# A change to a kernel

A Trainium2 kernel in raw Bass. Each change is traced through the code before it is run; then its result is given, and at the end why.

## The inputs

From the reference program:

~~~python
kernel_name = 'mk_seq_preln_d2_jaxref_r4_179e84'
~~~

The reference program's inputs, by name, type and shape:

~~~text
L0_attn_x: float32 [2, 4096, 512]
L0_attn_norm_w: float32 [512]
L0_attn_norm_b: float32 [512]
L0_attn_x_proj_w: float32 [256, 512]
L0_attn_dt_proj_w: float32 [512, 128]
L0_attn_dt_proj_b: float32 [512]
L0_attn_A_log: float32 [512, 64]
L0_attn_D_param: float32 [512]
L0_attn_out_proj_w: float32 [512, 512]
L0_ffn_router_w: float32 [512, 8]
L0_ffn_expert_w: float32 [8, 512, 512]
L0_ffn_expert_b: float32 [8, 512]
L1_attn_ln_scale: float32 [512]
L1_attn_ln_bias: float32 [512]
L1_attn_Wx: float32 [512, 512]
L1_attn_Ww: float32 [512, 512]
L1_attn_bw: float32 [512]
L1_attn_Wk: float32 [512, 512]
L1_attn_Wv: float32 [512, 512]
L1_attn_Wr: float32 [512, 512]
L1_attn_Wo: float32 [512, 512]
L1_ffn_ln_gamma: float32 [512]
L1_ffn_ln_beta: float32 [512]
L1_ffn_spline_bases: float32 [64, 8, 16]
L1_ffn_spline_slopes: float32 [64, 8, 16]
L1_ffn_output_scale: float32 [64]
~~~

## The kernel

This version passes the check below. Parts that the changes do not touch are left out, as marked.

~~~python
from contextlib import ExitStack
import concourse.bass as bass
from concourse import mybir
ALU = mybir.AluOpType
ACT = mybir.ActivationFunctionType
AX = mybir.AxisListType
F32 = mybir.dt.float32
P = 128
T = 512
EPS = 1e-5
SUB = 8
HEADS = 8
class Count:
    def __init__(self, sem, per):
        self.sem, self.per, self.n, self.item = sem, per, 0, 0
    def start(self, eng):
        eng.sem_inc(self.sem, 2 * self.per)
# ... lines 18 to 25 left out
    def link(self, eng, ins):
        self.inc(ins)
        eng.wait_ge(self.sem, (self.item + 2) * self.per + self.n)
    def wait(self, eng, item, n):
        eng.wait_ge(self.sem, (item + 2) * self.per + n)
    def wait_freed(self, eng, item):
        eng.wait_ge(self.sem, (item + 1) * self.per)
    def wait_before(self, eng, item):
        eng.wait_ge(self.sem, (item + 2) * self.per)
    def wait_all(self, eng, item):
        eng.wait_ge(self.sem, (item + 3) * self.per)
def skewed(eng, items, pieces):
    def turn(m, par, ahead=True, behind=True):
# ... lines 39 to 46 left out
    if items > 2:
        with eng.Fori(0, items // 2 - 1) as m:
            turn(m, 0)
            turn(m, 1)
    turn(items // 2 - 1, 0)
    turn(items // 2 - 1, 1, ahead=False)
def staggered(eng, items, pieces):
    def turn(m, par, most=2):
# ... lines 55 to 57 left out
    for before in (2, 1):
# ... lines 59 to 61 left out
    if items > 2:
        with eng.Fori(0, items // 2 - 1) as m:
            turn(m, 0)
            turn(m, 1)
    turn(items // 2 - 1, 0, 1)
    turn(items // 2 - 1, 1, 0)
def in_turn(eng, items, only):
    with eng.Fori(0, items // 2) as m:
        for par in range(2):
# ... lines 71 to 73 left out
def hold(eng, ticks):
    eng.sem_inc(ticks, 1)
def norm_dve(dve, ticks, cnt, roots, item, root_n, out, x, st, mv, ve, r0, rr, tmp, tiles):
# ... lines 77 to 79 left out
    hold(dve, ticks)
# ... lines 81 to 85 left out
    cnt.link(dve, dve.tensor_tensor(tmp, r0, r0, ALU.mult))
    cnt.link(dve, dve.tensor_tensor(tmp, tmp, ve, ALU.mult))
    cnt.link(dve, dve.tensor_scalar(tmp, tmp, -0.5, 1.5, ALU.mult, ALU.add))
    cnt.link(dve, dve.tensor_tensor(rr, r0, tmp, ALU.mult))
    for j in range(tiles):
        last = dve.tensor_scalar(out[:, j, :], x[:, j, :], mv[:, j, 0:1], rr[:, j:j + 1], ALU.subtract, ALU.mult)
# ... lines 92 to 95 left out
def pre_phase(nc, NCH, D, x_d, xp_d, dtw_d, nw_d, nb_d, dtb_d, ident_d, dt_s, vr_s, z_s, bc_s, br_s):
    Q = D // P
    J = T // P
    with ExitStack() as ctx:
        sb = lambda n, s: ctx.enter_context(nc.sbuf_tensor("pre_" + n, s, F32))
        ps = lambda n, s: ctx.enter_context(nc.psum_tensor("pre_" + n, s, F32))
        sem = lambda n: ctx.enter_context(nc.semaphore("pre_" + n))
        tp = ps("tp", [P, 2, Q, T])
        x = sb("x", [P, 2, J, D]); z = sb("z", [P, 2, J, D]); zh = sb("zh", [P, 2, J, D])
        zt = sb("zt", [P, 2, Q, T]); znt = sb("znt", [P, 2, Q, T])
        dl = sb("dl", [P, T]); bc = sb("bc", [P, 2, T])
        xb = sb("xb", [P, 2, Q, T]); ab = sb("ab", [P, 2, Q, T]); dt = sb("dt", [P, 2, Q, T]); v = sb("v", [P, 2, Q, T])
# ... lines 108 to 128 left out
        def _(sp):
# ... lines 130 to 136 left out
            def store(c, par, half):
                proj_steps.wait(sp, c, Q + 2)
                sp.dma_start(z_s[c], zt[:, par]).then_inc(outs[par], 16)
                sp.dma_start(bc_s[c], bc[:, par]).then_inc(outs[par], 16)
# ... lines 141 to 156 left out
        def _(dve):
# ... lines 158 to 178 left out
            def softplus(c, par, half):
                act_steps.wait_all(dve, c)
                proj_steps.link(dve, dve.scalar_tensor_tensor(out=dt[:, par], in0=xb[:, par], scalar=0.0, in1=ab[:, par], op0=ALU.max, op1=ALU.add))
                proj_steps.inc(dve.tensor_tensor(v[:, par], dt[:, par], znt[:, par], ALU.mult))
            skewed(dve, NCH, [(0, turned), (1, first_norm), (0, copies), (1, second_norm), (0, softplus)])
        @block.scalar
        def _(act):
            act_steps.start(act)
            act.wait_ge(consts, 96)
            row_copies.start(act)
            act.sem_inc(rows_out, 32)
            def columns(c, par, half):
                act_steps.begin(c)
                proj_steps.wait_freed(act, c)
                pe_steps.wait(act, c, 1)
                for q in range(Q):
                    act_steps.inc(act.activation(znt[:, par, q, :], tp[:, par, q, :], ACT.Identity, bias=nb[:, q:q + 1], scale=nw[:, q:q + 1]))
                for q in range(Q):
                    pe_steps.wait(act, c, 5 + q)
                    act_steps.inc(act.activation(xb[:, par, q, :], tp[:, par, q, :], ACT.Identity, bias=dtb[:, q:q + 1]))
            def rows(c, par, half):
                row_copies.begin(c)
                act.wait_ge(rows_out, (c + 1) * 32)
                row_turns.wait(act, c, 1)
                row_copies.inc(act.copy(br[:].rearrange("p j n -> p (j n)"), tp[:, par, 0, :]))
                for j in (1, 2, 3, 0):
                    row_turns.wait(act, c, 2 + (j - 1) % J)
                    row_copies.inc(act.copy(vr[:, j, :], tp[:, par, j, :]))
                row_copies.wait_all(act, c)
                act.dma_start(br_v[c], br[:]).then_inc(rows_out, 16)
                act.dma_start(vr_v[c], vr[:]).then_inc(rows_out, 16)
            def exponents(c, par, half):
                act_steps.wait(act, c, 2 * Q)
                act_steps.link(act, act.activation(ab[:, par], xb[:, par], ACT.Abs))
                act_steps.link(act, act.activation(ab[:, par], ab[:, par], ACT.Exp, scale=-1.0))
                act_steps.inc(act.activation(ab[:, par], ab[:, par], ACT.Ln, bias=1.0))
            skewed(act, NCH, [(1, columns), (0, rows), (1, exponents)])
            act.wait_ge(rows_out, (NCH + 1) * 32)
        @block.tensor
        def _(pe):
            pe_steps.start(pe)
            row_turns.start(pe)
            pe.wait_ge(consts, 96)
            def work(c, par, half):
                pe_steps.begin(c)
                norm_steps.wait_all(pe, c)
                act_steps.wait_freed(pe, c)
                row_copies.wait_freed(pe, c)
                def turn(src, free):
                    for q in range(Q):
                        free(q)
                        for j in range(J):
                            mm = pe.transpose(tp[:, par, q, j * P:(j + 1) * P], src[:, par, j, q * P:(q + 1) * P], ident[:])
                    pe_steps.inc(mm)
                proj_steps.wait_freed(pe, c)
                turn(zh, lambda q: None)
                turn(z, lambda q: act_steps.wait(pe, c, q + 1))
                proj_steps.wait(pe, c, Q)
                for i in range(2):
                    for q in range(Q):
                        mm = pe.matmul(tp[:, par, i, :], xp[:, q, i * P:(i + 1) * P], znt[:, par, q, :], start=(q == 0), stop=(q == Q - 1))
                    pe_steps.inc(mm)
                proj_steps.wait(pe, c, Q + 2)
                for q in range(Q):
                    pe_steps.inc(pe.matmul(tp[:, par, q, :], dtw[:, q * P:(q + 1) * P], dl[:], start=True, stop=True))
            def turn_rows(c, par, half):
                row_turns.begin(c)
                act_steps.wait_all(pe, c)
                proj_steps.wait_all(pe, c)
                for j in range(J):
                    mm = pe.transpose(tp[:, par, 0, j * P:(j + 1) * P], bc[:, par, j * P:(j + 1) * P], ident[:])
                row_turns.inc(mm)
                for j in (1, 2, 3, 0):
                    if j == 0:
                        row_copies.wait(pe, c, 1)
                    for q in range(Q):
                        mm = pe.transpose(tp[:, par, j, q * P:(q + 1) * P], v[:, par, q, j * P:(j + 1) * P], ident[:])
                    row_turns.inc(mm)
            skewed(pe, NCH, [(1, work), (0, turn_rows)])
def scan_phase(nc, B, L, a_log, d_diag, ident_d, half_ident_d, dt_s, vr_s, z_s, bc_s, br_s, y_s):
    NS = a_log.shape[2]
    Q = a_log.shape[1]
    KC = L // T
    NCH = B * KC
    HP = P // 2
    G, K = 2, T // P
# ... lines 265 to 270 stand in the diff
        sem = lambda n: ctx.enter_context(nc.semaphore("scan_" + n))
        y_ps = ps("y", [P, Q, T])
        u_ps = ps("u", [P, 2, G, T // G, 2])
        dt = sb("dt", [P, 2, Q, T]); v = sb("v", [P, 2, K, Q, P]); z = sb("z", [P, 2, Q, T]); bt = sb("bt", [P, 2, K, NS])
        dg = sb("dg", [P, 2, K, HP, 2])
        a = sb("a", [P, Q, 2, T]); h = sb("h", [P, Q, 2, T]); hc = sb("hc", [P, Q, 2, T])
        cb = sb("cb", [P, B * NS, P]); yo = sb("yo", [P, Q, T])
        carry = sb("carry", [P, Q, NS]); into = sb("into", [P, NCH]); onward = sb("onward", [P, NCH])
        alog = sb("alog", [P, Q, NS]); aexp = sb("aexp", [P, Q, NS]); aneg = sb("aneg", [P, Q, NS])
# ... lines 280 to 286 stand in the diff
        h_ready = sem("h_ready")
        hc_ready = sem("hc_ready")
        hc_used = sem("hc_used")
        saved = sem("saved")
        y_copied = sem("y_copied")
        ticks = {e: sem("ticks_" + e) for e in ("pool", "act")}
        v_view = vr_s.rearrange("(c g k p) d -> c g p k d", g=G, k=K, p=HP)
# ... lines 294 to 306 stand in the diff
                sp.dma_start(dst[:], src).then_inc(consts, 16)
            def load(c, par):
                sp.wait_ge(dg_ready, (c + 1) * PAIRS)
                for g in range(G):
                    sp.dma_start(bt[g * HP:(g + 1) * HP, par], b_view[c, g, :, :, 0:NS]).then_inc(bt_in[par], 16)
                sp.wait_ge(a_ready, (c + 1) * PER)
                sp.dma_start(dt[:, par], dt_s[c]).then_inc(dt_in[par], 16)
                sp.wait_ge(u_ready, (c + 1) * PER)
                for g in range(G):
                    sp.dma_start(v[g * HP:(g + 1) * HP, par].rearrange("p k q d -> p k (q d)"), v_view[c, g]).then_inc(v_in[par], 16)
# ... lines 317 to 346 stand in the diff
            act.sem_inc(dg_ready, 2 * PAIRS)
            act.sem_inc(saved, 2)
            act.sem_inc(y_out, 16)
            act.wait_ge(consts, 64)
            act.activation(aexp[:], alog[:], ACT.Exp).then_inc(aneg_ready, 1)
            act.wait_ge(aneg_ready, 1)
            act.mul(aneg[:], aexp[:], -1.0).then_inc(aneg_ready, 1)
            act.wait_ge(aneg_ready, 2)
            act.wait_ge(filled, 7)
            def diagonals(par, first, buf, pieces):
                for k, n in pieces:
                    last = act.activation(dg[:, buf, k, :, n], half[:], ACT.Identity, scale=bt[:, par, k, bass.ds(first + n, 1)])
                return last
            def copy_out(c):
                act.wait_ge(y_out, (c + 1) * 16)
                act.wait_ge(hc_used, c * PER + Q)
                for j in range(K):
                    act.copy(yo[:, j, :], y_ps[:, j, :]).then_inc(y_copied, 1)
                act.wait_ge(y_copied, (c + 1) * K)
                act.dma_start(y_view[c], yo[:]).then_inc(y_out, 16)
            def chunk(c, par, p, last):
                act.wait_ge(dt_in[par], (p + 1) * 16)
                def save(i, keep, q0, first):
                    act.wait_ge(h_ready, i + Q + 1)
                    hold(act, ticks["act"])
                    act.activation(carry[:, q0:q0 + 2, bass.ds(first, 2)], h[:, q0:q0 + 2, :, T - 1], ACT.Identity, scale=keep[:, bass.ds(c, 1)]).then_inc(saved, 1)
                def pair(m, buf, before, ahead):
                    for q in range(Q):
                        i = c * PER + m * Q + q
                        act.wait_ge(h_ready, i + 1)
                        for n in range(2):
                            ins = act.activation(a[:, q, n, :], dt[:, par, q, :], ACT.Exp, scale=aneg[:, q, bass.ds(m * 2 + n, 1)])
                        ins.then_inc(a_ready, 1)
                        if q == 1:
                            save(i - 2, *before)
                        if q == 3:
                            save(i - 2, onward, 0, m * 2)
                        if ahead is None or q == 0:
                            continue
                        if q == 1:
                            act.wait_ge(u_ready, EARLY + i - 1)
                        ins = diagonals(*ahead, 1 - buf, {1: ((0, 0), (0, 1), (1, 0)), 2: ((1, 1), (2, 0), (2, 1)), 3: ((3, 0), (3, 1))}[q])
                        if q == 3:
                            ins.then_inc(dg_ready, 1)
                pair(0, 0, (into, 2, NS - 2), (par, 2))
                copy_out(c)
                pair(1, 1, (onward, 2, 0), (par, 4))
                with act.Fori(1, PAIRS // 2 - 1) as mm:
                    for buf in range(2):
                        pair(mm * 2 + buf, buf, (onward, 2, (mm * 2 + buf - 1) * 2), (par, (mm * 2 + buf + 1) * 2))
                pair(PAIRS - 2, 0, (onward, 2, NS - 6), (par, NS - 2))
                if not last:
                    act.wait_ge(bt_in[1 - par], (p + 1 + par) * 32)
# ... lines 400 to 406 stand in the diff
        def _(pe):
            pe.sem_inc(u_ready, EARLY)
            pe.sem_inc(z_used, 2)
            pe.wait_ge(dd_ready, Q)
            pe.wait_ge(filled, 7)
            for q in range(Q):
                mm = pe.matmul(y_ps[:, q, :], ident[:], hc[:, q, 0, :], start=True, stop=True)
                if q == 0:
                    mm.then_inc(hc_used, 1)
            def chunk(c, par, p, last):
                pe.wait_ge(v_in[par], (p + 1) * 32)
                def inputs(m, q, buf):
                    i = c * PER + m * Q + q
                    pe.wait_ge(h_ready, i + 3)
                    if q == 0:
                        pe.wait_ge(dg_ready, 2 * PAIRS + c * PAIRS + m + 1)
                    for k in range(K):
                        for g in range(G):
                            row = slice(g * HP, (g + 1) * HP)
                            mm = pe.matmul(u_ps[:, q % 2, g, k * HP:(k + 1) * HP, :], v[row, par, k, q, :], dg[row, buf, k], start=True, stop=True)
                    mm.then_inc(u_ready, 1)
                def reduce(i, q):
                    pe.wait_ge(hc_ready, i + Q + 1)
                    for n in range(2):
                        for j in range(K):
                            mm = pe.matmul(y_ps[:, j, q * P:(q + 1) * P], hc[:, q, n, j * P:(j + 1) * P], ident[:], is_transpose=True, start=False, stop=True, skip_group_check=True)
                    mm.then_inc(hc_used, 1)
                def pair(m, buf):
                    for q in range(Q):
                        inputs(m, q, buf)
                        if q == 3 and isinstance(m, int) and m == 0:
                            pe.wait_ge(z_in[par], (p + 1) * 16)
                            for j in range(K):
                                pe.wait_ge(y_copied, c * K + j + 1)
                                for k in range(Q):
                                    mm = pe.matmul(y_ps[:, j, k * P:(k + 1) * P], z[:, par, k, j * P:(j + 1) * P], dd[:, k, :], start=(k == 0), stop=True, skip_group_check=True)
                            mm.then_inc(z_used, 1)
                        reduce(c * PER + m * Q + q - 3, (q + 1) % Q)
                pair(0, 0)
                pair(1, 1)
                with pe.Fori(1, PAIRS // 2) as mm:
                    for buf in range(2):
                        pair(mm * 2 + buf, buf)
# ... lines 450 to 456 stand in the diff
            dve.memset(h[:], 0.0).then_inc(filled, 1)
            dve.memset(hc[:], 0.0).then_inc(filled, 1)
            dve.memset(carry[:], 0.0).then_inc(filled, 1)
            dve.memset(into[:], 1.0).then_inc(filled, 1)
            dve.memset(onward[:], 1.0).then_inc(filled, 1)
            dve.wait_ge(filled, 5)
            dve.memset(into[:, 0:NCH:KC], 0.0).then_inc(filled, 1)
            dve.memset(onward[:, KC - 1:NCH:KC], 0.0).then_inc(filled, 1)
            dve.wait_ge(filled, 7)
            dve.wait_ge(consts, 64)
            for q in range(Q):
                dve.tensor_scalar(dd[:, q, :], ident[:], dcol[:, q:q + 1], None, ALU.mult).then_inc(dd_ready, 1)
            with dve.Fori(0, NCH) as c:
                with dve.Fori(0, PAIRS) as m:
                    for q in range(Q):
                        i = c * PER + m * Q + q
                        dve.wait_ge(u_ready, EARLY + i + 1)
                        dve.wait_ge(a_ready, EARLY + i + 1)
                        dve.wait_ge(hc_ready, i + 1)
                        dve.wait_ge(saved, (c * PAIRS + m) * 2 + 2 + q // 2)
                        for n in range(2):
                            ins = dve.tensor_tensor_scan(h[:, q, n, :], a[:, q, n, :], u_ps[:, q % 2, :, :, n].rearrange("p g t -> p (g t)"),
                                                         carry[:, q, bass.ds(m * 2 + n, 1)], ALU.mult, ALU.add)
                        ins.then_inc(h_ready, 1)
def mid_phase(nc, NCH, D, x_d, y_s, wout_d, w0_d, b0_d, ns_d, nb_d, wx_d, ww_d, bw_d, wk_d, wr_d, wv_d, ident_d, x2_s, a_s, k_s, r_s, v_s):
    Q = D // P
    J = T // P
    NI = P // SUB
    def by_step(t, q):
        return t[:, :, q, :].rearrange("p (m t) i -> p m t i", t=SUB)
    def in_order(row):
        return row.rearrange("p (m i t) -> p m t i", i=NI, t=SUB)
    with ExitStack() as ctx:
        sb = lambda n, s: ctx.enter_context(nc.sbuf_tensor("mid_" + n, s, F32))
        ps = lambda n, s: ctx.enter_context(nc.psum_tensor("mid_" + n, s, F32))
        sem = lambda n: ctx.enter_context(nc.semaphore("mid_" + n))
        pa = ps("pa", [P, Q, T]); pb = ps("pb", [P, Q, T])
        yr = sb("yr", [P, 2, J, D]); yt = sb("yt", [P, Q, T]); x = sb("x", [P, 2, J, D]); x2 = sb("x2", [P, 2, J, D]); h = sb("h", [P, J, D])
        ht = sb("ht", [P, Q, T]); xnt = sb("xnt", [P, 2, Q, T]); wxw = sb("wxw", [P, Q, D])
        at = sb("at", [P, T // SUB // NI * SUB, Q, NI]); kt = sb("kt", [P, T // SUB // NI * SUB, Q, NI]); rt = sb("rt", [P, T // SUB // NI * SUB, Q, NI]); vv = sb("vv", [P, J, D])
        w = {n: sb(n, [P, Q, D]) for n in ("wout", "w0", "wx", "ww", "wk", "wr", "wv")}
        b0 = sb("b0", [P, 1, D]); ident = sb("ident", [P, P])
        ns = sb("ns", [P, Q]); nb = sb("nb", [P, Q]); bw = sb("bw", [P, Q]); bwn = sb("bwn", [P, Q])
        st = sb("st", [P, J, 6]); mv = sb("mv", [P, J, 2]); ve = sb("ve", [P, J])
        half_neg = sb("half_neg", [P, J]); r0 = sb("r0", [P, J]); rr = sb("rr", [P, J]); tmp = sb("tmp", [P, J])
        consts = sem("consts"); ticks_dve = sem("ticks_dve"); half_ready = sem("half_ready"); bwn_ready = sem("bwn_ready")
        y_in = [sem(f"y_in{i}") for i in range(2)]
        x_in = [sem(f"x_in{i}") for i in range(2)]
        x2_out = [sem(f"x2_out{i}") for i in range(2)]
        outs = sem("outs")
        norm_steps = Count(sem("norm_steps"), 2 * J + 3 * NORM_DVE)
        root_steps = Count(sem("root_steps"), 4)
        turn_steps = Count(sem("turn_steps"), 3 * Q)
        ffn_steps = Count(sem("ffn_steps"), 1 + 2 * J + 2)
        proj_steps = Count(sem("proj_steps"), 4 * Q)
        actp_steps = Count(sem("actp_steps"), 2 * Q)
        fold_in = sem("fold_in"); folded = sem("folded"); wxw_ready = sem("wxw_ready")
        dvep_steps = Count(sem("dvep_steps"), 2 * Q)
        CONSTS = 10
        S_X1, S_H, S_X2 = J, J + NORM_DVE, 2 * J + NORM_DVE
        xv = x_d.rearrange("(c j p) d -> c p j d", j=J, p=P)
        yv = y_s.rearrange("c (j p) d -> c p j d", p=P)
        x2v = x2_s.rearrange("(c j p) d -> c p j d", j=J, p=P)
        vv_out = v_s.rearrange("(c j p) d -> c p j d", j=J, p=P)
        block = ctx.enter_context(nc.Block())
        @block.sync
        def _(sp):
            for dst, src in ((w["wx"], wx_d), (w["ww"], ww_d)):
                sp.dma_start(dst[:], src).then_inc(fold_in, 16)
            loads = [(w["wout"], wout_d), (w["w0"], w0_d), (w["wk"], wk_d), (w["wr"], wr_d), (w["wv"], wv_d),
                     (b0, b0_d.partition_broadcast(P)), (ident, ident_d), (ns, ns_d), (nb, nb_d), (bw, bw_d)]
            for dst, src in loads:
                sp.dma_start(dst[:], src).then_inc(consts, 16)
            for par in range(2):
                sp.sem_inc(x2_out[par], 16)
            sp.sem_inc(outs, 64)
            def load(c, par, half):
                ffn_steps.wait_freed(sp, c)
                sp.dma_start(yr[:, par], yv[c + 1]).then_inc(y_in[par], 16)
                sp.dma_start(x[:, par], xv[c]).then_inc(x_in[par], 16)
# ... lines 537 to 553 left out
        def _(pool):
# ... lines 555 to 558 left out
            def roots(c, par, half):
# ... lines 560 to 562 left out
                root_steps.inc(pool.tensor_tensor(x[:, par], x[:, par], b0[:].broadcast_to([P, J, D]), ALU.add))
# ... lines 564 to 703 left out
def pipelined(eng, items, pieces):
# ... lines 705 to 710 left out
    for before in range(deep, 0, -1):
# ... lines 712 to 714 left out
    with eng.Fori(0, (items - tail) // 2) as m:
        turn(m, 0, deep)
        turn(m, 1, deep)
    for k in range(tail):
        turn((items - tail) // 2 + k // 2, k % 2, tail - 1 - k)
def core_phase(nc, D, H, L, a_s, k_s, r_s, v_s, x2_s, wo_d, gam_d, bet_d, slopes_d, key_row_d, key_pattern_d, mask_d, hmask_d, ident_d, x3_s, oh_out, xs_out, ext_out):
    B = 2
    ITEMS = B * L // P
    Q = D // P
# ... lines 724 to 727 left out
    HP = P // 2
    E = D // H
    TPC = T // P
    with ExitStack() as ctx:
        sb = lambda n, s: ctx.enter_context(nc.sbuf_tensor("core_" + n, s, F32))
        ps = lambda n, s: ctx.enter_context(nc.psum_tensor("core_" + n, s, F32))
        sem = lambda n: ctx.enter_context(nc.semaphore("core_" + n))
        sc_ps = ps("sc_ps", [P, 2, T]); at_ps = ps("at_ps", [P, 2, Q, P]); o_ps = ps("o_ps", [P, Q, P])
# ... lines 736 to 738 left out
        rr = sb("rr", [P, SUB, W, C]); first = sb("first", [P, 2, W, C]); rk = sb("rk", [P, 2, W, SUB, C])
# ... lines 740 to 775 left out
        after = Count(sem("after"), 20)
# ... lines 777 to 793 left out
        def _(sp):
            for dst, src in ((wo, wo_d), (gam, gam_d.partition_broadcast(P)), (bet, bet_d.partition_broadcast(P)), (key_row, key_row_d), (pattern, key_pattern_d), (mask, mask_d),
# ... lines 796 to 800 left out
            def load_decays(i, par, m):
                c = m // TPC + par * (L // T)
                t = m % TPC
                chain.wait_freed(sp, i)
                hold(sp, ticks_sp)
                for dst, src in ((a, a_s), (k, k_s), (r, r_s)):
                    sp.dma_start(dst[:, par].rearrange("p t c -> p (t c)"), src[c, :, bass.ds(t * SUB * C, SUB * C)]).then_inc(ins_a[par], 16)
            def load_rows(i, par, m):
                after.wait(sp, i - 2, S_X3)
                hold(sp, ticks_sp)
                pe_b.wait_freed(sp, i)
                hold(sp, ticks_sp)
                sp.dma_start(v[:, par], v_s[bass.ds((m + par * (L // P)) * P, P), :]).then_inc(ins_b[par], 16)
                sp.dma_start(x[:, par], x2_s[bass.ds((m + par * (L // P)) * P, P), :]).then_inc(ins_b[par], 16)
            def store(i, par, m):
                act_r.wait(sp, i, 1)
                hold(sp, ticks_sp)
                sp.dma_start(x3_s[bass.ds((m + par * (L // P)) * P, P), :], xo[:, par]).then_inc(x3_out[par], 16)
# ... lines 819 to 827 left out
        def _(pool):
# ... lines 829 to 837 left out
            def keys(i, par, m):
# ... lines 839 to 842 left out
                def join(l):
# ... lines 844 to 846 left out
                    if l + 1 == LEVELS:
                        return pool_a.inc(pool.tensor_tensor(total[:, par], left, right, ALU.mult))
                    left, right = (t.rearrange("p (c e) -> p c e", e=2) for t in (left, right))
                    return pool_a.inc(pool.tensor_tensor(pair_ends(joint[l + 1][:]), left, right, ALU.mult))
                def widen(l):
                    cut = lambda t: t.rearrange("p (c n) -> p c n", n=1 << l)
                    by = ends(l, par).rearrange("p (c n) -> p c n", n=1).broadcast_to([P, 2 * (C >> l), 1 << l])
                    return pool_a.inc(pool.tensor_tensor(cut(far[l + 1][:]), cut(factors(l, par)), by, ALU.mult))
                def half(l, kind):
# ... lines 856 to 858 left out
                    src, dst, e = (rk[:, par, SUB], steps(kc[:, par, l - 1]), 0) if kind else (first[:, par, 0:SUB], qr[:, par, l - 1], 1)
                    pool_a.inc(pool.tensor_tensor(dst.rearrange("p t (c n) -> p t c n", n=n), joined(src, n, e), joined(f, n, e).broadcast_to(shape), ALU.mult))
# ... lines 861 to 873 left out
                for kind, src, dst in ((1, rk[:, par, SUB], steps(kl[:, par])), (0, first[:, par, 0:SUB], ql[:, par])):
                    f = far[LEVELS][:, kind * C:(kind + 1) * C].rearrange("p (o c) -> p o c", o=1).broadcast_to([P, SUB, C])
                    pool_a.inc(pool.tensor_tensor(dst, src, f, ALU.mult))
            def pick(i, par, m):
                after.wait(pool, i, S_OH)
                hold(pool, ticks_pool)
                pool_b.inc(pool.tensor_tensor(pr[:].rearrange("p (n e) -> p n e", e=8), xf[:].rearrange("p (n e) -> p n e", e=8),
                                              oh[:, bass.ds(par * (L // P) + m, 1), :].rearrange("p o (n e) -> p (o n) e", e=1).broadcast_to([P, NT, 8]), ALU.mult))
            pipelined(pool, ITEMS, [(0, root), (2, keys), (0, pick)])
        @block.vector
        def _(dve):
# ... lines 885 to 900 left out
            dve.tensor_copy(heads[:], hmask[:, 0:P:E].rearrange("p (h o) -> p h o", o=1).broadcast_to([P, 2, P // 8])).then_inc(tiles_ready, 1)
            dve.wait_ge(slope_signs, 1)
            for q in range(Q):
                dve.tensor_scalar(tiles[:, q, :], pattern[:, q, :], slope_sign[:, q:q + 1], None, ALU.mult).then_inc(tiles_ready, 1)
            def state(i, par, m):
# ... lines 906 to 908 left out
                for q in range(Q):
                    last = dve.scalar_tensor_tensor(out=s[:, par, q, :], in0=s[:, par, q, :], scalar=total[:, par, q:q + 1], in1=su_ps[:, q, :], op0=ALU.mult, op1=ALU.add)
# ... lines 911 to 915 left out
            def norms(i, par, m):
                after.link(dve, dve.bn_stats(st[:], x3[:]))
                hold(dve, ticks_dve)
                after.link(dve, dve.bn_aggr(mv[:], st[:]))
                after.inc(dve.scalar_tensor_tensor(out=ve[:], in0=eps_mul[:], scalar=mv[:, 1:2], in1=eps_add[:], op0=ALU.mult, op1=ALU.add))
                pool_b.wait(dve, i, 1)
                after.link(dve, dve.tensor_tensor(tmp[:], r0[:], r0[:], ALU.mult))
                after.link(dve, dve.scalar_tensor_tensor(out=tmp[:], in0=tmp[:], scalar=-0.5, in1=ve[:], op0=ALU.mult, op1=ALU.mult))
                after.link(dve, dve.scalar_tensor_tensor(out=rt[:], in0=tmp[:], scalar=1.5, in1=r0[:], op0=ALU.add, op1=ALU.mult))
                after.inc(dve.tensor_scalar(keep[:, 0:1], rt[:, 0:1], 1.0, None, ALU.add))
                after.inc(dve.tensor_scalar(keep[:, 1:2], rt[:, 0:1], mv[:, 0:1], -1.0, ALU.mult, ALU.mult))
                after.link(dve, dve.scalar_tensor_tensor(out=xf[:], in0=x3[:], scalar=mv[:, 0:1], in1=gam[:], op0=ALU.subtract, op1=ALU.mult))
                after.inc(dve.scalar_tensor_tensor(out=xf[:], in0=xf[:], scalar=rt[:, 1:2], in1=bet[:], op0=ALU.mult, op1=ALU.add))
            def decays(i, par, m):
# ... lines 930 to 935 left out
                for j in range(SUB - 1, -1, -1):
                    shape = [P, W - j, C]
                    decayed = chain.inc(dve.tensor_tensor((rr[:, j - 1] if j else first[:, par])[:, j:W], rr[:, j, j:W], a[:, par, j:j + 1, :].broadcast_to(shape), ALU.mult))
                    chain.inc(dve.tensor_tensor(rk[:, par, j:W, j, :], rr[:, j, j:W], k[:, par, j:j + 1, :].broadcast_to(shape), ALU.mult))
                    chain.wait(dve, i, decayed)
                chain.inc(dve.tensor_copy(pair_ends(own[:, par]), first[:, par, SUB].rearrange("p (c e) -> p c e", e=2)))
            def spread_scores(i, par, m):
# ... lines 943 to 946 left out
                for h2 in range(2):
                    own_scores = scores_ps.rearrange("p t (q h) -> p h q t", h=2)[:, h2].rearrange("p q (o t) -> p q o t", o=1).broadcast_to(shape)
                    last = dve.tensor_tensor(at_ps[:, h2].rearrange("p q (i t) -> p q i t", t=SUB), own_scores,
                                             mask[:].rearrange("p (o i t) -> p o i t", o=1, t=SUB).broadcast_to(shape), ALU.mult)
                spread.inc(last)
            def route(i, par, m):
                at = lambda t: t[:, bass.ds(par * (L // P) + m, 1), :].rearrange("p o n -> p (o n)")
# ... lines 954 to 958 left out
                after.inc(dve.tensor_scalar(pen[:], at(oh), 2.0 * BIG, -BIG, ALU.mult, ALU.add))
                pool_b.wait_all(dve, i)
                hold(dve, ticks_dve)
                after.link(dve, dve.tensor_reduce(at(xs), pr[:].rearrange("p (n e) -> p e n", e=8), AX.X, ALU.add))
                hold(dve, ticks_dve)
# ... lines 964 to 1015 left out
        def _(pe):
# ... lines 1017 to 1026 left out
            def tree(i, par, m):
# ... lines 1028 to 1031 left out
                hold(pe, ticks_pe)
                for l in range(LEVELS):
                    size = 1 << l
                    n = SUB * size
                    for c in range(NI // (2 * size)):
                        at = 2 * n * c
                        for q in range(Q):
                            b = q * (NI // 2) + size * c
                            for h2 in range(2):
                                hr = slice(h2 * HP, (h2 + 1) * HP)
# ... lines 1042 to 1045 left out
                                else:
                                    reads = first[hr, par, 0:SUB, 2 * b + 1]
# ... lines 1048 to 1050 left out
                                mm = pe.matmul(at_ps[lo:lo + rows, h2, q, at + n:at + 2 * n], keys, reads, start=False, stop=True, skip_group_check=True, tile_position=(h2 * HP, lo))
# ... lines 1052 to 1114 left out
def final_phase(nc, D, N, x3_s, oh_s, xs_s, ext_s, table_d, grid_d, ident_d, out_d):
    NT, GRID = oh_s.shape[2], 16
    TILES = N // P
    NCH = N // T
    J = T // P
# ... lines 1120 to 1122 left out
    with ExitStack() as ctx:
        sb = lambda n, s: ctx.enter_context(nc.sbuf_tensor("fin_" + n, s, F32))
        ps = lambda n, s: ctx.enter_context(nc.psum_tensor("fin_" + n, s, F32))
        sem = lambda n: ctx.enter_context(nc.semaphore("fin_" + n))
        rows = ps("rows", [P, 2, J, T])
# ... lines 1128 to 1161 left out
        def _(pool):
            placed.start(pool)
            pool.wait_ge(consts, 96)
            pool.partition_all_reduce(exta[:].rearrange("p e n -> p (e n)"), ext[:].rearrange("p e n -> p (e n)"), P, bass.bass_isa.ReduceOp.max).then_inc(ext_all, 1)
            def place(c, par, half):
# ... lines 1167 to 1169 left out
                for j in range(J):
                    last = pool.tensor_tensor(add[:, par, j].rearrange("p (n e) -> p n e", e=SL), oh[:, bass.ds(c * J + j, 1), :].rearrange("p o (n e) -> p (o n) e", e=1).broadcast_to([P, NT, SL]),
                                              delta[:, par, j:j + 1, :].broadcast_to([P, NT, SL]), ALU.mult)
# ... lines 1173 to 1175 left out
        def _(dve):
# ... lines 1177 to 1185 left out
            for e in range(2):
                link(dve.tensor_tensor(pr[:], oh[:], exta[:, e:e + 1, :].broadcast_to([P, TILES, NT]), ALU.mult))
                link(dve.tensor_reduce(lim[:, e, :], pr[:], AX.X, ALU.add))
            link(dve.scalar_tensor_tensor(out=diff[:], in0=lim[:, 0, :], scalar=1.0, in1=lim[:, 1, :], op0=ALU.mult, op1=ALU.add))
# ... lines 1190 to 1192 left out
            link(dve.tensor_tensor(u[:], xs[:], lim[:, 1, :].rearrange("p (t o) -> p t o", o=1).broadcast_to(wide), ALU.add))
            link(dve.tensor_tensor(u[:], u[:], rec[:].rearrange("p (t o) -> p t o", o=1).broadcast_to(wide), ALU.mult))
            link(dve.tensor_scalar(u[:], u[:], 0.0, TOP, ALU.max, ALU.min))
            link(dve.tensor_scalar(u16[:], u[:], float(GRID), None, ALU.mult))
            flat = lambda t: t[:].rearrange("p t e -> p (t e)")
            link(dve.tensor_tensor(ge[:].rearrange("p t e g -> p (t e) g"), flat(u16).rearrange("p (t o) -> p t o", o=1).broadcast_to([P, TILES * SL, GRID + 1]),
                                   grid[:].rearrange("p (o g) -> p o g", o=1).broadcast_to([P, TILES * SL, GRID + 1]), ALU.is_ge))
# ... lines 1200 to 1202 left out
            link(dve.scalar_tensor_tensor(out=u16[:], in0=gi[:], scalar=-1.0 / GRID, in1=u[:], op0=ALU.mult, op1=ALU.add))
            link(dve.tensor_scalar(u16[:], u16[:], float(GRID), None, ALU.mult))
            def splines(c, par, half):
# ... lines 1206 to 1208 left out
                for j in range(J):
                    last = dve.tensor_tensor(wv[:, j], rows[:, par, j, 0:TW - 1].rearrange("p (k g) -> p k g", k=2),
                                             hot[:, bass.ds(c * J + j, 1)].rearrange("p o e g -> p o (e g)").broadcast_to([P, 2, SL * GRID]), ALU.mult)
# ... lines 1212 to 1214 left out
                spline.link(dve, dve.tensor_tensor(d, bs[:, :, 1, :], u16[:, bass.ds(c * J, J), :], ALU.mult))
                spline.link(dve, dve.tensor_tensor(d, d, bs[:, :, 0, :], ALU.add))
                spline.inc(dve.tensor_tensor(d, d, rows[:, par, :, TW - 1:TW].broadcast_to([P, J, SL]), ALU.mult))
# ... lines 1218 to 1224 left out
        def _(act):
# ... lines 1226 to 1228 left out
            def copy(c, par, half):
                copied.begin(c)
                turned.wait(act, c, 1)
                copied.inc(act.copy(oht[:, par], rows[0:NT, par, :, T - P:T]))
            def stage(c, par, half):
                staged.begin(c)
                turned.wait_freed(act, c)
                hold(act, ticks_act)
                staged.inc(act.copy(ohc[:, par], oh[:, bass.ds(c * J, J), :]))
            skewed(act, NCH, [(1, stage), (0, copy)])
        @block.tensor
        def _(pe):
            turned.start(pe)
            pe.wait_ge(consts, 96)
            def look_up(c, par, half):
# ... lines 1244 to 1246 left out
                for j in range(J):
                    mm = pe.matmul(rows[0:NT, par, j, T - P:T], ohc[:, par, j, :], ident[:], start=True, stop=True)
# ... lines 1249 to 1254 left out
def program(nc, x, a_log, d_col, norm_w, norm_b, x_proj, dt_proj, dt_bias, out_proj, ffn_w, ffn_b,
            ln_scale, ln_bias, wx, ww, bw, wk, wv, wr, wo, gamma, beta, slopes, table,
            ident, half_ident, key_row, key_pattern, sub_mask, head_mask, grid, out):
    B, L, D = x.shape
    N = B * L
    NCH = N // T
    Q = D // P
    scratch = lambda name, shape: nc.dram_tensor("scratch_" + name, shape, F32, kind="Internal").ap()
    by_column = [NCH, P, Q, T]
# ... lines 1264 to 1267 left out
    y_s = scratch("y", [NCH + 1, T, D])
    bc_s = scratch("bc", [NCH, P, T])
# ... lines 1270 to 1274 left out
    a_s, k_s, r_s = (scratch(n, [NCH, P, Q * T]) for n in ("a", "k", "r"))
    pre_phase(nc, NCH, D, x_rows, x_proj, dt_proj, norm_w, norm_b, dt_bias, ident, dt_s, vr_s, z_s, bc_s, br_s)
    scan_phase(nc, B, L, a_log, d_col, ident, half_ident, dt_s, vr_s, z_s, bc_s, br_s, y_s)
# ... lines 1278 to 1280 left out
def kernel(**inputs):
# ... lines 1282 to 1285 left out
    f = {n: _np.asarray(a) for n, a in inputs.items()}
    rows = lambda a: _np.ascontiguousarray(a.reshape(a.shape[0] // P, P, -1).transpose(1, 0, 2))
    turned = lambda a: rows(a.T)
    column = lambda a: _np.ascontiguousarray(a.reshape(-1, P).T)
    D = f["L0_attn_x"].shape[2]
# ... lines 1291 to 1294 left out
    const = lambda row: _np.ascontiguousarray(_np.broadcast_to(row.astype(_np.float32), (P, row.shape[-1])))
    arrays = {
# ... lines 1297 to 1302 left out
        "dt_proj": _np.ascontiguousarray(f["L0_attn_dt_proj_w"].T),
# ... lines 1304 to 1331 left out
    for name, a in arrays.items():
# ... lines 1333 to 1339 left out
~~~

## The check

Each version is built for the chip and then run in the instruction-level simulator with its race detector on. The run must end, and the outputs must be finite and agree with the reference within bounds. A version can fail by a data race, a semaphore race, a deadlock, NaN or inf, wrong values, a read of memory that it has not written, or a refusal by the build. The simulator fills memory that was never written with NaN and refuses most reads of bytes that still belong to an earlier tile. The race detector takes semaphore waits and drains, with what follows from them, as order. Queue order serves between TensorE's matmuls and transposes, except in the row-tile case below; on another engine it does not order a compute instruction's write after an earlier compute instruction's read, whatever the distance. It also counts as data races, when nothing orders them, two engines on one PSUM bank and 32-partition quadrant, reads included; two matmuls from different row tiles of one tiling mode into one bank and quadrant; and two Pool instructions in which different Q7 cores both read or both write the same 16 partitions, the cores being counted from each operand's start partition. A wait on an engine's compute instruction covers its earlier compute instructions. Most reads of SBUF or PSUM bytes last written under another tensor's name are refused, padding included.

## Change 1, to the kernel above

~~~diff
--- before.py
+++ after.py
@@ -265,6 +265,8 @@
     PAIRS = NS // 2
     PER = PAIRS * Q
     EARLY = 2 * PER
+    PARTS = 4
+    PART = NS // PARTS
     with ExitStack() as ctx:
         sb = lambda n, s: ctx.enter_context(nc.sbuf_tensor("scan_" + n, s, F32))
         ps = lambda n, s: ctx.enter_context(nc.psum_tensor("scan_" + n, s, F32))
@@ -280,7 +282,7 @@
         ident = sb("ident", [P, P]); half = sb("half", [P, HP]); dd = sb("dd", [P, Q, P]); dcol = sb("dcol", [P, Q])
         consts = sem("consts"); aneg_ready = sem("aneg_ready"); dd_ready = sem("dd_ready"); filled = sem("filled")
         dt_in, v_in, z_in, bt_in = ([sem(f"{n}{i}") for i in range(2)] for n in ("dt_in", "v_in", "z_in", "bt_in"))
-        y_out = sem("y_out"); cb_in = sem("cb_in"); z_used = sem("z_used")
+        y_out = sem("y_out"); cb_in = [sem(f"cb_in{i}") for i in range(PARTS)]; cb_rest = sem("cb_rest"); z_used = sem("z_used")
         a_ready = sem("a_ready")
         u_ready = sem("u_ready")
         dg_ready = sem("dg_ready")
@@ -294,13 +296,9 @@
         y_view = y_s.rearrange("c (j p) d -> c p j d", p=P)
         b_view = br_s.rearrange("(c g k p) n -> c g p k n", g=G, k=K, p=HP)
         block = ctx.enter_context(nc.Block())
-        def by_chunk(eng, chunk):
-            if NCH > 2:
-                with eng.Fori(0, NCH // 2 - 1) as p:
-                    for par in range(2):
-                        chunk(p * 2 + par, par, p, False)
-            for par in range(2):
-                chunk(NCH - 2 + par, par, NCH // 2 - 1, par == 1)
+        def by_chunk(chunk):
+            for c in range(NCH):
+                chunk(c, c % 2, c // 2, c == NCH - 1)
         @block.sync
         def _(sp):
             for dst, src in ((alog, a_log), (ident, ident_d), (dcol, d_diag), (half, half_ident_d)):
@@ -317,30 +315,42 @@
                 sp.wait_ge(z_used, c + 1)
                 sp.dma_start(z[:, par], z_s[c]).then_inc(z_in[par], 16)
             load(0, 0)
-            for b in range(B):
-                sp.dma_start(cb[:, b * NS:(b + 1) * NS, :], bc_s[b * KC, HP:HP + NS, 0:P].partition_broadcast(P)).then_inc(cb_in, 16)
+            def load_c(b, n):
+                sp.dma_start(cb[:, b * NS + n * PART:b * NS + (n + 1) * PART, :], bc_s[b * KC, HP + n * PART:HP + (n + 1) * PART, 0:P].partition_broadcast(P)).then_inc(cb_rest if b else cb_in[n], 16)
+            for n in range(PARTS):
+                load_c(0, n)
             load(1, 1)
+            for b in range(1, B):
+                for n in range(PARTS):
+                    load_c(b, n)
             with sp.Fori(1, NCH // 2) as k:
                 for par in range(2):
                     load(k * 2 + par, par)
         @block.gpsimd
         def _(pool):
             pool.sem_inc(hc_ready, Q)
-            pool.wait_ge(cb_in, 16 * B)
             pool.wait_ge(filled, 5)
-            with pool.Fori(0, B) as b:
-                with pool.Fori(0, KC) as k:
-                    with pool.Fori(0, PAIRS) as m:
-                        for q in range(Q):
-                            i = (b * KC + k) * PER + m * Q + q
-                            pool.wait_ge(h_ready, i + Q + 1)
-                            pool.wait_ge(hc_used, i + 1)
-                            hold(pool, ticks["pool"])
-                            pool.tensor_tensor(
-                                hc[:, q].rearrange("p n (r j) -> p n r j", j=P),
-                                h[:, q].rearrange("p n (r j) -> p n r j", j=P),
-                                cb[:, bass.ds(b * NS + m * 2, 2), :].rearrange("p n (x j) -> p n x j", x=1).broadcast_to([P, 2, T // P, P]), ALU.mult
-                            ).then_inc(hc_ready, 1)
+            def items(c, b, first, pairs):
+                with pool.Fori(0, pairs) as k:
+                    m = first + k
+                    for q in range(Q):
+                        i = c * PER + m * Q + q
+                        pool.wait_ge(h_ready, i + Q + 1)
+                        pool.wait_ge(hc_used, i + 1)
+                        hold(pool, ticks["pool"])
+                        pool.tensor_tensor(
+                            hc[:, q].rearrange("p n (r j) -> p n r j", j=P),
+                            h[:, q].rearrange("p n (r j) -> p n r j", j=P),
+                            cb[:, bass.ds(b * NS + m * 2, 2), :].rearrange("p n (x j) -> p n x j", x=1).broadcast_to([P, 2, T // P, P]), ALU.mult
+                        ).then_inc(hc_ready, 1)
+            for n in range(PARTS):
+                pool.wait_ge(cb_in[n], 16)
+                items(0, 0, n * (PAIRS // PARTS), PAIRS // PARTS)
+            for b in range(B):
+                if b:
+                    pool.wait_ge(cb_rest, 16 * PARTS * (B - 1))
+                with pool.Fori(b == 0, KC) as k:
+                    items(b * KC + k, b, 0, PAIRS)
         @block.scalar
         def _(act):
             act.sem_inc(a_ready, EARLY)
@@ -400,7 +410,7 @@
                 pair(PAIRS - 1, 1, (onward, 2, NS - 4), None if last else (1 - par, 0))
             act.wait_ge(bt_in[0], 32)
             diagonals(0, 0, 0, [(k, n) for k in range(K) for n in range(2)]).then_inc(dg_ready, 1)
-            by_chunk(act, chunk)
+            by_chunk(chunk)
             copy_out(NCH)
             act.wait_ge(y_out, 16 * (NCH + 2))
         @block.tensor
@@ -450,7 +460,7 @@
                 if last:
                     for q in range(1, Q):
                         reduce((c + 1) * PER - Q + q, q)
-            by_chunk(pe, chunk)
+            by_chunk(chunk)
         @block.vector
         def _(dve):
             dve.sem_inc(h_ready, Q)
~~~

### Trace

1. Hunks in order.
   - Hunk 1 adds `PARTS = 4` and `PART = NS // PARTS`.
   - Hunk 2 turns the semaphore `cb_in` into four semaphores and adds `cb_rest`.
   - Hunk 3 replaces the Fori form of `by_chunk` with a Python loop over all NCH chunks.
   - Hunk 4 splits SP's loads of `cb` into `load_c(b, n)`, with `load(1, 1)` after batch 0. It rewrites the Pool nest around `items`, which touches `cb`, `h`, `hc`, `hc_ready` and `hc_used`.
   - Hunks 5 and 6 change the calls in ACT and PE to `by_chunk(chunk)`.

2. Does dividing by PARTS lose states? `bc` has 128 rows and C begins at row HP = 64. NS is read from `a_log`. With NS = 64: PAIRS = 32, PART = 16, PAIRS // PARTS = 8. With NS = 16 the numbers are 8, 4 and 2. Any multiple of 8 divides evenly. Part n holds states n*PART to (n+1)*PART - 1, and the pairs of part n run from n*8 to n*8 + 7, which are states 16n to 16n + 15. The two splits agree.

3. Does each part of `cb` get the right rows? Part 3 of batch 0 writes `cb[:, 48:64, :]` from `bc_s[0, 112:128, 0:P]`. Part 0 of batch 1 writes `cb[:, 64:80, :]` from `bc_s[KC, 64:80, 0:P]`. The old DMA took `HP:HP + NS` into `b * NS:(b + 1) * NS`. The four parts tile that exactly, with the same broadcast over partitions and a contiguous last dim. Source and destination both have shape [128, 16, 128].

4. Can a `cb_in` or `cb_rest` wait pass before the data has landed? By the Trainium skill's DMA page, only the full 16 of a transfer means that all its data has landed, and two transfers on one semaphore can fill each other's count. Each `cb_in[n]` receives one DMA, because `cb_rest if b else cb_in[n]` picks it only at b = 0, and the wait is for 16. `cb_rest` receives PARTS*(B-1) DMAs, and the wait is `16 * PARTS * (B - 1)`. For B = 2 that is 64 of 64, the whole total, so no partial mix meets it. A B of 1 would skip that wait and also the DMAs.

5. Pool, first trips. n = 0: wait `cb_in[0]` ≥ 16, then `items(0, 0, 0, 8)`. k = 0, q = 0 gives m = 0 and i = 0; it waits `h_ready` ≥ 5 (Q = 4) and `hc_used` ≥ 1, and reads cb states 0 and 1. k = 7, q = 3 gives m = 7 and i = 31, reading states 14 and 15, inside part 0. n = 1 starts at m = 8, i = 32, states 16 and 17, covered by `cb_in[1]`. n = 3 ends at m = 31, i = 127, states 62 and 63. Chunk 0 is therefore 128 items with no gap.

6. Pool, the rest. At b = 0, `pool.Fori(b == 0, KC)` starts at 1, so c = 1 begins at i = 128, directly after 127. These items read any state of batch 0, and all four `cb_in` waits already lie earlier on the queue. At b = 1 comes the `cb_rest` wait, then Fori from 0, so c = KC. The last is c = 2*KC - 1 = NCH - 1, m = 31, i = NCH*128 - 1. The total of `hc_ready` increments is unchanged, so PE's `wait_ge(hc_ready, i + Q + 1)` sees the same sequence.

7. Is `Fori(True, KC)` a legal bound? A Python bool is an int and True has value 1. No printed line shows the builder refusing it. The Trainium skill does not say. It stays as a small risk. KC = 1 would give an empty range at b = 0.

8. Is `m = first + k` a legal expression with an int on the left? DVE already forms `EARLY + i + 1` with i a loop expression, and `b * KC + k` has the same form. In `items` the inner k is a local of its own, so the caller's k, handed over as part of c, is not disturbed. The nesting of dynamic loops on Pool falls from three to two.

9. Can SP's new order block? `load(1, 1)` stands before the batch 1 parts. Its waits are `dg_ready` ≥ 2*PAIRS, `a_ready` ≥ 2*PER, `u_ready` ≥ 2*PER and `z_used` ≥ 2. The starting increments give 2*PAIRS, EARLY = 2*PER, EARLY and 2. ACT issues its own before any wait, and PE issues `u_ready` and `z_used` first. So `load(1, 1)` needs no compute. The batch 1 parts then go out before the Fori at k = 1, whose waits need progress in chunk 0. Of the `cb` loads, that progress needs only `cb_in[0..3]`, issued before all of it. No cycle forms.

10. Pool lost its early wait for all of `cb`. Did that wait order anything else? Of `cb`, `h` and `hc`, which the items touch, it covered only the `cb` DMAs. The memsets of `h` and `hc` are covered by `pool.wait_ge(filled, 5)`, still first before any item. The first overwrite of `hc` slot 0 is ordered behind the PE matmul by `hc_used` ≥ 1. Slots 1 to 3 wait for 2, 3 and 4, which come only from the `reduce` calls behind PE's starting matmuls, and the wait on a later PE instruction covers these.

11. Unrolled chunks on ACT and PE. Old: c = 2p + par, and for the last two NCH - 2 + par with p = NCH//2 - 1. New: c % 2, c // 2. With NCH = 8, c = 5 gives par 1, p 2; c = 7 gives par 1, p 3, last True. These are equal for an even NCH, and SP's `Fori(1, NCH // 2)` supplies pairs as before. Middle trip, c = 3, ACT: `dt_in[1]` ≥ 32, the second load of parity 1. At its end, `bt_in[0]` ≥ (1 + 1 + 1)*32 = 96, the third pair of bt loads on parity 0, which is chunk 4. That is right.

12. Do integer values break a helper? `isinstance(m, int) and m == 0` tests m, not c, and pair(0, 0) still passes the int while the Fori passes an expression, so the z matmuls are emitted once per chunk. At c = 0 the smallest waits are: `reduce(-3, 1)` waits `hc_ready` ≥ 2 against a start of Q, and `save(-1, ...)` waits `h_ready` ≥ 4 against a start of 4. Both are positive. Int c was already used for the last two chunks, including `bass.ds(c, 1)` and `y_view[c]` in `copy_out`, with the largest immediates. The tail `copy_out(NCH)` is unchanged.

13. PSUM, the diagonals and the carry keep their waits, since the same `chunk` bodies are emitted in the same order. On PE, `last` is True only at c = NCH - 1, so the closing reduces come once. The only callers of `by_chunk` in view are ACT and PE, and both have the new form.

14. Space and semaphores: SBUF and PSUM do not grow. Four more semaphores are entered in this phase, for roughly 32 in all, against the 256 on the core in the Trainium skill's overview, of which some are reserved.

15. Weighing: the riskiest new access is Pool's read of `cb` for batch 1 and for parts 1 to 3 of chunk 0, now that the overall wait is gone. `pool.wait_ge(cb_in[n], 16)` closes it in chunk 0, and `pool.wait_ge(cb_rest, 16 * PARTS * (B - 1))` closes it after. What remains is the bool as a loop bound. No fault was found, so the forecast is a pass.

Verdict before the run: it passes the check (chance of passing: 90 in 100).

### Result

The version passed the check. It also gave the right result on a Trainium2 chip.

## Why change 1 passed

A near version failed with a semaphore race:

~~~text
SemaphoreRace: Pool (I-1348) waits for semaphore $128 scan_cb_in0 >= 16, which can be met by SP (I-1251) (incremented it to 16) and also by SP (I-1265) (incremented it to 32): on hardware the wait may pass after either.
~~~

From that version to this one:

~~~diff
--- before.py
+++ after.py
@@ -283,5 +283,5 @@
         consts = sem("consts"); aneg_ready = sem("aneg_ready"); dd_ready = sem("dd_ready"); filled = sem("filled")
         dt_in, v_in, z_in, bt_in = ([sem(f"{n}{i}") for i in range(2)] for n in ("dt_in", "v_in", "z_in", "bt_in"))
-        y_out = sem("y_out"); cb_in = [sem(f"cb_in{i}") for i in range(4)]; z_used = sem("z_used")
+        y_out = sem("y_out"); cb_in = [sem(f"cb_in{i}") for i in range(PARTS)]; cb_rest = sem("cb_rest"); z_used = sem("z_used")
         a_ready = sem("a_ready")
         u_ready = sem("u_ready")
@@ -317,5 +317,5 @@
             load(0, 0)
             def load_c(b, n):
-                sp.dma_start(cb[:, b * NS + n * PART:b * NS + (n + 1) * PART, :], bc_s[b * KC, HP + n * PART:HP + (n + 1) * PART, 0:P].partition_broadcast(P)).then_inc(cb_in[n], 16)
+                sp.dma_start(cb[:, b * NS + n * PART:b * NS + (n + 1) * PART, :], bc_s[b * KC, HP + n * PART:HP + (n + 1) * PART, 0:P].partition_broadcast(P)).then_inc(cb_rest if b else cb_in[n], 16)
             for n in range(PARTS):
                 load_c(0, n)
@@ -349,6 +349,5 @@
             for b in range(B):
                 if b:
-                    for n in range(PARTS):
-                        pool.wait_ge(cb_in[n], 16 * (b + 1))
+                    pool.wait_ge(cb_rest, 16 * PARTS * (B - 1))
                 with pool.Fori(b == 0, KC) as k:
                     items(b * KC + k, b, 0, PAIRS)
~~~

The weakest place is Pool's first wait on each part of `cb`. SP issues the batch 1 parts with nothing that waits for Pool to have passed its batch 0 waits. `load(1, 1)` sits between them, but its waits are met by the starting increments.

In the near version both batches counted on `cb_in[n]`. The message says so: Pool's wait for `scan_cb_in0 >= 16` can be met by SP (I-1251), which raised it to 16, and by SP (I-1265), which raised it to 32.

The line `.then_inc(cb_rest if b else cb_in[n], 16)` removes that. Each `cb_in[n]` gets one DMA and reaches 16 once. Pool reads batch 1 only after `pool.wait_ge(cb_rest, 16 * PARTS * (B - 1))`, the semaphore's whole total.

The message shows the fault: the wait can also be met by an increment that it does not count and that is ordered neither after the wait nor after the increments that it counts. The Trainium skill's "DMA: Bandwidth & Descriptors" gives the hardware ground: two DMAs in flight on one semaphore can fill each other's count, so a threshold below their total can pass before the first has landed. The old kernel used one `cb_in` for B DMAs, safe because it waited once for `16 * B`.

The trace in hindsight. The forecast was right. Step 4 decided it: one DMA per `cb_in[n]`, and a wait for the full total on `cb_rest`.

Step 12 says "the smallest waits are" 2 and 4. Smaller ones stand at c = 0: `act.wait_ge(h_ready, i + 1)` and `pe.wait_ge(y_copied, c * K + j + 1)` both start at 1. All are positive, so its conclusion holds.

Step 14 says "roughly 32 in all"; the printed scan semaphores come to 29.

Steps 2 and 7 turn on the values of NS and KC. The pass settles both for the checked shapes, and shows that `pool.Fori(b == 0, KC)` builds.

To carry over. When one bulk DMA is split so that a consumer can start early, give each early wait a semaphore that no later unordered DMA also increments, and wait on one that unordered DMAs share only for the whole total of those DMAs.
